# A change to a kernel

A Trainium2 kernel in raw Bass. Each change is traced through the code before it is run; then its result is given, and at the end why.

## The inputs

The reference program's inputs, by name, type and shape:

~~~text
x: float32 [16, 128, 256]
ctx_1024: float32 [16, 128, 256]
mask_Bx1xS2_ik1: int32 [16, 1, 128]
L0_ffn_in_proj_w: float32 [4, 768, 256]
L0_ffn_in_proj_b: float32 [4, 768]
L0_ffn_out_proj_w: float32 [4, 256, 256]
L0_ffn_out_proj_b: float32 [4, 256]
L0_ffn_ln1_w: float32 [4, 256]
L0_ffn_ln1_b: float32 [4, 256]
L0_ffn_lin1_w: float32 [4, 1024, 256]
L0_ffn_lin1_b: float32 [4, 1024]
L0_ffn_lin2_w: float32 [4, 256, 1024]
L0_ffn_lin2_b: float32 [4, 256]
L0_ffn_ln2_w: float32 [4, 256]
L0_ffn_ln2_b: float32 [4, 256]
L0_ffn_gate_w: float32 [4, 256]
L0_ffn_gate_b: float32 [4]
L1_xattn_Wq: float32 [256, 256]
L1_xattn_bq: float32 [256]
L1_xattn_Wk: float32 [256, 256]
L1_xattn_bk: float32 [256]
L1_xattn_Wv: float32 [256, 256]
L1_xattn_bv: float32 [256]
L1_xattn_Wo: float32 [256, 256]
L1_xattn_bo: float32 [256]
L1_ffn_index_b: int32 [512]
L1_ffn_index_t: int32 [512]
L1_ffn_sw1: float32 [128, 256]
L1_ffn_sb1: float32 [128]
L1_ffn_sw2: float32 [128, 256]
L1_ffn_sb2: float32 [128]
L1_ffn_sw3: float32 [256, 128]
L1_ffn_sb3: float32 [256]
L1_ffn_s_ln_g: float32 [128]
L1_ffn_s_ln_b: float32 [128]
L1_ffn_sg_w: float32 [1, 256]
L1_ffn_sg_b: float32 [1]
L1_ffn_eg_w: float32 [8, 256]
L1_ffn_eg_b: float32 [8]
L1_ffn_exp_bias: float32 [8]
L1_ffn_ew1: float32 [8, 128, 256]
L1_ffn_eb1: float32 [8, 128]
L1_ffn_ew2: float32 [8, 128, 256]
L1_ffn_eb2: float32 [8, 128]
L1_ffn_ew3: float32 [8, 256, 128]
L1_ffn_eb3: float32 [8, 256]
L1_ffn_sel_ln_g: float32 [128]
L1_ffn_sel_ln_b: float32 [128]
~~~

## The kernel

This version passes the check below. Parts that the changes do not touch are left out, as marked.

~~~python
import concourse.bass as bass
from concourse import mybir
from contextlib import ExitStack
B, S, D = 16, 128, 256
KC = D // 128
H, HD = 16, 16
E, TOPK = 4, 2
DFF = 1024
FC = DFF // 128
EM, HM, M = 8, 128, 512
MT = M // 128
UNITS = B * TOPK
# ... lines 13 to 17 left out
W_QKV, W_OUT, W_L1, W_L2 = 0, KC * 3 * D, KC * 4 * D, KC * 4 * D + KC * DFF
W_EXP = W_L2 + FC * D
W_ALL = E * W_EXP
# ... lines 21 to 32 left out
R_STAGE, R_TVEC, R_COMB = 0, 2 * TCH + 160, 2304
# ... lines 34 to 39 left out
B_QK = DFF
B_ALL = DFF + 2 * D
def encoder_kernel(nc, x_d, ctx_d, mask_d, w_d, wc_d, vec_d, vc_d, b1_d, gw_d, gb_d, tw_d, tvec_d, tg_d, tb_d,
# ... lines 43 to 47 left out
    ds = bass.ds
    stack = ExitStack()
    with stack:
        def sb(name, shape, dt=f32):
            return stack.enter_context(nc.sbuf_tensor(name, shape, dt))
        ps = stack.enter_context(nc.psum_tensor("ps", [128, 8, 512], f32))
        x = sb("x", [128, B * D])
        w_hi = sb("w_hi", [128, W_ALL], bf16)
        w_lo = sb("w_lo", [128, W_ALL], bf16)
        vec = sb("vec", [128, V_ALL])
        b1hl = sb("b1hl", [128, B_ALL], bf16)
# ... lines 59 to 91 left out
        xh = sb("xh", [128, KC, 128], bf16)
        xl = sb("xl", [128, KC, 128], bf16)
        h = sb("h", [128, DFF])
        hh = sb("hh", [128, FC, 128], bf16)
        hl = sb("hl", [128, FC, 128], bf16)
# ... lines 97 to 115 left out
        comb = vec[:, R_COMB:R_COMB + MT * 3 * D]
        rows = w_lo[:, W_ALL - 16 * M:].bitcast(f32).rearrange("p (k m) -> p k m", m=M)
# ... lines 118 to 121 left out
        def sem(name):
            return stack.enter_context(nc.semaphore(name))
        (x_in0, x_in1, x_in2, ctx_in00, ctx_in01, ctx_in10, ctx_in11, cst_in, kst_in, mask_in, w_in0, w_in1, vec_in, b1_in, gw_in, wc_in, vc_in,
         tvec_in) = (sem(n) for n in (
# ... lines 126 to 128 left out
        cst_ready, ones_ready, vones_ready, b1_zero, b1_hi, b1_ready, w_hi_ready, w_lo_ready, wc_hi_ready, wc_ready = (
            sem(n) for n in ("cst_ready", "ones_ready", "vones_ready", "b1_zero", "b1_hi", "b1_ready", "w_hi_ready",
                             "w_lo_ready", "wc_hi_ready", "wc_ready"))
        (a_stats, a_var, a_veps, a_rstd, a_q, a_T, a_hi, a_split, a_s, a_m01, a_neg, a_sm, a_sn, a_max, a_bias,
         a_p, a_pT, a_pTs, a_pv, a_rsum, a_keep, a_x, a_gstats, a_gvar, a_gveps, a_grstd, a_g, a_gm, a_gmean) = (
            sem("a_" + n) for n in ("stats", "var", "veps", "rstd", "q", "T", "hi", "split", "s", "m01", "neg", "sm",
                                    "sn", "max", "bias", "p", "pT", "pTs", "pv", "rsum", "keep", "x", "gstats", "gvar",
                                    "gveps", "grstd", "g", "gm", "gmean"))
        g_prod, g_log, g_fill, g_dve, g_exp, g_ready = (
            sem("g_" + n) for n in ("prod", "log", "fill", "dve", "exp", "ready"))
        (y_stats, y_var, y_veps, y_rstd, y_ready, yT_psum, yT_hi, yT_ready) = (
            sem("y_" + n) for n in ("stats", "var", "veps", "rstd", "ready", "T_psum", "T_hi", "T_ready"))
        (qk_psum, v_psum, v_sb, qkT_hi, qk_split, s_psum, m_max, m_hi, m_split, mT_psum, mT_sb, st_psum,
         pT_a, pT_b, oT_psum, oT_sb, o_row, o_rsum, o_sb, oo_psum, oo_hi, oo_split, proj_psum, ybo_ready) = (
            sem(n) for n in ("qk_psum", "v_psum", "v_sb", "qkT_hi", "qk_split", "s_psum", "m_max", "m_hi",
                             "m_split", "mT_psum", "mT_sb", "st_psum", "pT_a", "pT_b", "oT_psum", "oT_sb", "o_row",
                             "o_rsum", "o_sb", "oo_psum", "oo_hi", "oo_split", "proj_psum", "ybo_ready"))
# ... lines 146 to 162 stand in the diff
        d_xT, d_xhi, d_xsplit, d_gl, d_gb, d_ge, d_sel, d_diff, d_we, d_oT, d_oTs = (
            a_T, a_hi, a_split, a_s, a_bias, a_p, a_max, a_keep, a_pTs, a_pT, a_m01)
        d_bc, d_ohb, d_xm, d_h, d_e, d_var, d_veps, d_rstd, d_gn, d_gg, d_z, d_zT, d_zhi, d_zsplit, d_zm, d_o, d_fin = (
            a_pv, a_neg, a_gm, a_x, a_rsum, a_var, a_veps, a_rstd, a_q, a_g, a_sm, a_sn, a_gstats, a_gvar, a_grstd,
            a_gmean, a_gveps)
        C1, D1 = UNITS + 1, B + 1
        tg = sb("tg", [128, KC, EM + 1])
        tg_h = sb("tg_h", [128, KC, EM + 1], bf16)
        tg_l = sb("tg_l", [128, KC, EM + 1], bf16)
        tb = v[0:EM, :, :].rearrange("p h k -> p (h k)")
        ids = sb("ids", [128, 10, MT])
        gidx = sb("gidx", [128, MT], i32)
        sidx = sb("sidx", [128, MT], i32)
        dg = stage[:, 0, 0:9 * MT * (EM + 1)].rearrange("p (k t e) -> p k t e", k=9, t=MT)
        dsm = sb("dsm", [128, 8, MT])
        de = y2
        ohT = h[0:EM, 512:512 + M]
        ohTb = o[0:EM, :].bitcast(bf16)
        free = T_ALL
        ohb = w_hi[:, free:free + MT * EM * 128].rearrange("p (t e k) -> p t e k", t=MT, k=128)
        free += MT * EM * 128
        xm = w_hi[:, free:free + 2 * EM * 2 * KC * 128].rearrange("p (a e c k) -> p a e c k", a=2, e=EM, k=128)
        free += 2 * EM * 2 * KC * 128
        zm = w_hi[:, free:free + 2 * EM * 2 * 128].rearrange("p (a e c k) -> p a e c k", a=2, e=EM, k=128)
        xT = w_lo[:, T_ALL:T_ALL + MT * 2 * KC * 128].rearrange("p (t c k) -> p t c k", t=MT, k=128)
        zT = w_lo[:, T_ALL + 2048:T_ALL + 2560].rearrange("p (a c k) -> p a c k", a=2, k=128)
# ... lines 189 to 202 left out
        yca_hi, yca_lo = (ycT_hi, hh), (ycT_lo, hl)
        block = stack.enter_context(nc.Block())
        @block.sync
        def _(sp):
# ... lines 207 to 225 left out
            def bias_rows(e):
                sp.dma_start(vec[:, ds(e * V_EXP, V_EXP)],
                             vec_d[:, ds(e * V_EXP, V_EXP)].broadcast_to([128, V_EXP])).then_inc(vec_in, 16)
            def next_of_pair(i, parity, with_ctx):
                for j in range(2):
                    sp.wait_ge(w_lo_ready, i * 2 + (j + 1))
                    sp.dma_start(stage[:, j, :], w_d[:, ds(i * (2 * WCH) + (2 + j) * WCH, WCH)]).then_inc(
                        w_in1 if j else w_in0, 16)
                    if with_ctx:
                        sp.wait_ge(a_x, i * 2 + (j + 1))
                        sp.dma_start(ctx_a[parity][j], ctx_d[:, ds(i * (2 * D) + (4 + j) * D, D)]).then_inc(
# ... lines 237 to 249 left out
            sp.dma_start(ctxc[:, :], ctx_d[:, 0:D]).then_inc(c_ctx, 16)
            sp.wait_ge(yT_psum, B + 1)
            sp.dma_start(ctxc[:, :], ctx_d[:, D:2 * D]).then_inc(c_ctx, 16)
            sp.wait_ge(yT_psum, B + 2)
            sp.dma_start(ctxc[:, :], ctx_d[:, 2 * D:3 * D]).then_inc(c_ctx, 16)
            sp.wait_ge(y2_ready, UNITS)
            sp.dma_start(tstage[:, 0, :], tw_d[:, 0:TCH]).then_inc(tw_in0, 16)
            sp.dma_start(tstage[:, 1, :], tw_d[:, TCH:2 * TCH]).then_inc(tw_in1, 16)
# ... lines 258 to 262 left out
            def next_weights(c, j):
                sp.wait_ge(tw_lo, c - 1)
                sp.dma_start(tstage[:, j, :], tw_d[:, ds(c * TCH, TCH)]).then_inc(tw_in1 if j else tw_in0, 16)
            def next_context(b):
                sp.wait_ge(yT_psum, b + B)
                sp.dma_start(ctxc[:, :], ctx_d[:, ds(b * D, D)]).then_inc(c_ctx, 16)
            def put_tokens(b):
                sp.wait_ge(s_y, b + C1)
                sp.dma_start(comb_d[ds(b * S, S), 0:D], x[:, ds(b * D, D)]).then_inc(s_comb, 16)
                sp.dma_start(comb_d[ds(b * S, S), D:2 * D], t1[:, :]).then_inc(s_comb, 16)
            def put_shared(b):
                sp.wait_ge(s_sum, b + C1)
                sp.dma_start(shared_d[ds(b * S, S), :], acc[:, :]).then_inc(s_shared, 16)
                sp.dma_start(out[ds(b * S, S), :], fin[:, :]).then_inc(s_out, 16)
# ... lines 277 to 299 left out
            sp.wait_ge(s_comb, 16 * 2 * B)
            sp.wait_ge(s_shared, 16 * (B + 1))
            sp.wait_ge(s_out, 16 * (B + 1))
            sp.wait_ge(d_out, 16 * MT)
        @block.tensor
        def _(pe):
            mm = nc.tensor.matmul
            def transposed(src, bank, c0, n):
                for j in range(n):
                    last = nc.tensor.transpose(ps[:, bank, c0 + 128 * j:c0 + 128 * (j + 1)], src(j), ident)
                return last
            def split_products(dst, lhs_hi, lhs_lo, rhs_hi, rhs_lo, chunks, first=True, final=True):
                for j in range(chunks):
                    mm(dst, lhs_hi(j), rhs_hi(j), start=(first and j == 0), stop=False)
                    mm(dst, lhs_lo(j), rhs_hi(j), start=False, stop=False)
                    last = mm(dst, lhs_hi(j), rhs_lo(j), start=False, stop=(final and j == chunks - 1))
# ... lines 316 to 318 left out
            def gate_means(i):
                for j in range(2):
                    pe.wait_ge(a_g, i * 2 + (j + 1))
                    for c in range(KC):
                        last = mm(ps[:, 4 * j + 3, c:c + 1], tg2[j][:, 128 * c:128 * c + 128], ones[:, 0:1],
                                  start=True, stop=True)
                    last.then_inc(a_gm, 1)
            def pair(i, parity, gate, turn):
                n = [i * 2 + (j + 1) for j in range(2)]
                ctx = ctx_a[parity]
                for j in range(2):
# ... lines 330 to 332 left out
                    transposed(lambda c: ctx[j][:, 128 * c:128 * c + 128], 4 * j, 256, KC).then_inc(a_T, 1)
# ... lines 334 to 338 left out
                if gate is not None:
                    gate_means(gate)
# ... lines 341 to 343 left out
                for j in range(2):
                    pe.wait_ge(a_pTs, n[j])
                    if gate is not None:
                        pe.wait_ge(a_gmean, gate * 2 + (j + 1))
                    mm(ps[:, 4 * j + 3, 0:D], h[:, 512 + 128 * j:640 + 128 * j], ctx[j],
# ... lines 349 to 356 left out
            for c in range(KC):
                last = mm(ps[:, 5, 0:B * E], ones[:, :], gprod[:, c, :, :].rearrange("p b e -> p (b e)"),
                          start=(c == 0), stop=(c == KC - 1))
            last.then_inc(g_log, 1)
            def dense(bank, count):
                for _ in range(count):
                    mm(ps[:, bank, :], identb[:, :], kst[:, 0:512], start=True, stop=True)
            def prep(k, with_ctx, bank=4):
                pe.wait_ge(y_ready, k + 1)
                last = transposed(lambda c: y[:, 128 * c:128 * c + 128], bank, 0, KC)
                if with_ctx:
                    pe.wait_ge(c_ctx, (k - (B - 1)) * 16)
                    last = transposed(lambda c: ctxc[:, 128 * c:128 * c + 128], bank, 256, KC)
                last.then_inc(yT_psum, 1)
            def w_of(base, wh, wl, off, stride, width):
                return (lambda c: wh[:, ds(base + off + c * stride, width)],
                        lambda c: wl[:, ds(base + off + c * stride, width)])
            def row_of(e):
                return kst[:, ds(e + K_ROW, 1)].broadcast_to([128, 128])
            def projection_qk(n, k, base, e):
                pe.wait_ge(yT_ready, k + 1)
                for j in range(4):
                    dst = ps[:, 4, 128 * j:128 * j + 128]
                    mm(dst, b1hl[:, B_QK + 128 * j:B_QK + 128 * j + 128], row_of(e), start=True, stop=False)
                    for c in range(KC):
                        src = KC + c if base is None and j >= 2 else c
                        off = W_QKV + c * 3 * D + 128 * j
                        if base is None:
                            w1, w2 = wc_hi[:, off:off + 128], wc_lo[:, off:off + 128]
                        else:
                            w1, w2 = w_hi[:, ds(base + off, 128)], w_lo[:, ds(base + off, 128)]
                        mm(dst, w1, ycT_hi[:, src, :], start=False, stop=False)
                        mm(dst, w1, ycT_lo[:, src, :], start=False, stop=False)
                        last = mm(dst, w2, ycT_hi[:, src, :], start=False, stop=(c == KC - 1))
                last.then_inc(qk_psum, 1)
            def projection_v(n, base):
                if not isinstance(n, int) or n > 1:
                    pe.wait_ge(res1, n - 1)
                w = w_of(0, wc_hi, wc_lo, W_QKV + 2 * D, 3 * D, D) if base is None else w_of(
                    base, w_hi, w_lo, W_QKV + 2 * D, 3 * D, D)
                s0 = KC if base is None else 0
                split_products(ps[:, 5, 0:D], lambda c: ycT_hi[:, s0 + c, :], lambda c: ycT_lo[:, s0 + c, :], *w,
                               KC).then_inc(v_psum, 1)
            def scores(n, causal):
                pe.wait_ge(qkT_hi, n + 1)
                if causal:
                    for g in range(4):
                        mm(ps[:, g, :], identb[:, :], causb[:, 0:1, :].broadcast_to([128, 4, 128]),
                           start=True, stop=False)
                for c in range(KC):
                    for g in range(4):
                        r = slice(32 * g, 32 * g + 32)
                        last = mm(att[:, g, 2 * c:2 * c + 2, :], qh[r, c, :], khm[r, c, :, :],
# ... lines 410 to 415 left out
            def scores_T(n, causal):
                pe.wait_ge(qk_split, n + 1)
                pe.wait_ge(mT_sb, n + 1)
                if causal:
                    for g in range(4):
                        mm(ps[:, g, :], identb[:, :], causb[:, 1:2, :].broadcast_to([128, 4, 128]),
                           start=True, stop=False)
                for c in range(KC):
                    for s in range(2):
                        terms = ((khm, qh), (khm, ql), (klm, qh), (None, None))
                        for k, (kt, qt) in enumerate(terms):
                            for g in range(4):
# ... lines 428 to 431 left out
                                last = mm(att[:, g, 2 * c + s, :], lhs, rhs, start=(not causal and k == 0), stop=stop)
                            if 4 * (2 * c + s) + k == 15:
                                last.then_inc(st_psum, 1)
            def values(n, bank):
                pe.wait_ge(v_sb, n + 1)
                for g in range(4):
# ... lines 438 to 441 left out
                    for c in range(KC):
                        for s in range(2):
                            hd = head(g, c, s)
                            a, j = hd // 4, hd % 4
                            last = mm(ps[32 * j:32 * j + 32, bank, 128 * a:128 * a + 128], v[:, hd, :],
# ... lines 447 to 450 left out
                transposed(lambda a: oT[:, a, :], bank, 0, 4).then_inc(o_row, 1)
            def o_transposes(n, m):
                pe.wait_ge(o_sb, n + 1)
                if m is not None:
                    pe.wait_ge(v_sb, m + 1)
                transposed(lambda c: o[:, 128 * c:128 * c + 128], 5, 256, KC).then_inc(oo_psum, 1)
            def out_proj(n, base):
                pe.wait_ge(oo_split, n + 1)
                w = w_of(0, wc_hi, wc_lo, W_OUT, D, D) if base is None else w_of(base, w_hi, w_lo, W_OUT, D, D)
                split_products(ps[:, 5, 0:D], lambda c: ooh[:, c, :], lambda c: ool[:, c, :], *w,
                               KC).then_inc(proj_psum, 1)
            def x1_transposes(n):
                pe.wait_ge(x1_ready, n + 1)
                transposed(lambda c: x1[:, 128 * c:128 * c + 128], 6, 0, KC).then_inc(x1T_psum, 1)
            def hidden(n, half, base, e):
                if half == 0:
# ... lines 467 to 488 stand in the diff
                if j0 == 4:
                    pe.wait_ge(hl_b, n + 1)
                last = split_products(ps[:, 7, 0:D], lambda j: hh[:, j0 + j, :], lambda j: hl[:, j0 + j, :],
                                      lambda j: w_hi[:, ds(base + (W_L2 + (j0 + j) * D), D)],
                                      lambda j: w_lo[:, ds(base + (W_L2 + (j0 + j) * D), D)],
                                      j1 - j0, first=(j0 == 0), final=(j1 == FC))
                if j1 == FC:
                    last.then_inc(ff_psum, 1)
            def expert(u):
                return pe.value_load(chosen[0:1, ds(u, 1)], min_val=0, max_val=E - 1)
            def weights_of(u):
                e = expert(u)
                return e * W_EXP, e
            def places(u):
                known = {}
                def place(j):
                    if j not in known:
                        known[j] = weights_of(u[j])
                    return known[j]
                return place
            def block(u, j, k, place, next_k, causal_n=False, causal_m=False):
                n, m = u[j], u[j + 1]
                f = u[j - 1] if j > 0 else None
                m_base, m_e = (None, E) if causal_m else place(j + 1)
                if f is not None:
                    place(j - 1)
                if not causal_n:
# ... lines 516 to 532 stand in the diff
                o_transposes(n, m)
                scores(m, causal_m)
                if f is not None:
                    second(f, 0, 4, place(j - 1)[0])
                out_proj(n, None if causal_n else place(j)[0])
                if f is not None:
                    second(f, 4, FC, place(j - 1)[0])
                if next_k is not None:
                    pe.wait_ge(yT_ready, next_k + 1)
                if f is not None:
                    dense(6, 2)
                shift_transpose(m)
                if f is not None:
                    dense(6, 1)
            pe.wait_ge(g_ready, 1)
            pe.wait_ge(w_lo_ready, B)
            pe.wait_ge(w_hi_ready, B)
# ... lines 550 to 571 left out
            def sh_transposes(f):
                pe.wait_ge(s_y, f + C1)
                transposed(lambda c: t1[:, 128 * c:128 * c + 128], 7, 0, KC).then_inc(s_yT, 1)
            def sh_hidden(f):
                pe.wait_ge(s_ysplit, f + C1)
                split_products(ps[:, 7, 256:256 + 2 * HM], lambda c: xh[:, c, :], lambda c: xl[:, c, :],
                               *w_of(0, w_hi, w_lo, T_S12, 2 * HM, 2 * HM), KC).then_inc(s_h, 1)
            def sh_z(g):
                pe.wait_ge(s_z, g + C1)
                transposed(lambda c: h[:, 512:512 + HM], 6, 256, 1).then_inc(s_zT, 1)
            def sh_out(g):
                pe.wait_ge(s_zsplit, g + C1)
                split_products(ps[:, 6, 0:D], lambda c: hh[:, 0, :], lambda c: hl[:, 0, :],
                               *w_of(0, w_hi, w_lo, T_S3, D, D), 1).then_inc(s_o, 1)
            def block_c(b, parts, first_weights=False):
# ... lines 587 to 594 left out
                if "att" in parts:
                    if "sh2" in parts and not (isinstance(b, int) and b == 2):
                        pe.wait_ge(s_sh, b + (C1 - 3))
                    values(n, 6)
                if "sh1" in parts:
                    if first_weights:
                        pe.wait_ge(tw_lo, 2)
                        pe.wait_ge(tw_hi, 2)
# ... lines 603 to 610 left out
                if "next" in parts and "sh1" in parts:
                    pe.wait_ge(s_hb, b + (C1 - 1))
# ... lines 613 to 621 left out
                if "next" in parts:
                    if "prep" in parts:
                        pe.wait_ge(yT_ready, b + (B + 3))
                    if "sh1" in parts:
                        pe.wait_ge(s_hb, b + (C1 - 1))
# ... lines 627 to 636 left out
            pe.wait_ge(tw_lo, B)
            pe.wait_ge(tw_hi, B)
            pe.wait_ge(d_gather, 16 * MT)
            for t in range(MT):
                last = transposed(lambda c: comb[:, t * 3 * D + D + 128 * c:t * 3 * D + D + 128 * c + 128], 4 + t // 2,
# ... lines 642 to 657 left out
            def choice(t):
                if t > 0:
                    pe.wait_ge(d_ohb, D1 + t - 1)
                for e in range(EM):
                    last = mm(ps[:, 6 + e // 4, 128 * (e % 4):128 * (e % 4) + 128],
# ... lines 663 to 665 left out
            def chosen_products(dst, bias, t, masked, chunks, w0, stride):
                mm(dst, ohT[:, 128 * t:128 * t + 128], bias, start=True, stop=False)
                for e in range(EM):
                    for c in range(chunks):
                        w = slice(w0 + c * stride + D * e, w0 + c * stride + D * e + D)
                        mm(dst, masked[:, e, c, :], w_hi[:, w], start=False, stop=False)
                        mm(dst, masked[:, e, chunks + c, :], w_hi[:, w], start=False, stop=False)
                        last = mm(dst, masked[:, e, c, :], w_lo[:, w], start=False, stop=(e == EM - 1 and c == chunks - 1))
# ... lines 674 to 693 left out
        def _(act):
            A = nc.scalar.activation
            def copy(dst, src):
                return nc.scalar.copy(dst, src)
            act.wait_ge(cst_in, 16)
            copy(identb[:, :], ident)
            def pair(i):
                n = [i * 2 + (j + 1) for j in range(2)]
                for j in range(2):
                    act.wait_ge(a_T, n[j])
                    copy(yca_hi[j][:, 0:4, :], ps[:, 4 * j, :].rearrange("p (c k) -> p c k", k=128)).then_inc(a_hi, 1)
                act.wait_ge(w_in0, i * 16 + 16)
                copy(w_hi[:, ds(i * (2 * WCH), WCH)], stage[:, 0, :]).then_inc(w_hi_ready, 1)
                for j in range(2):
                    act.wait_ge(a_bias, n[j])
                    A(ta[j][:, 0:128], ta[j][:, 128:256], ACT.Exp, bias=mx[:, 8 * j + 1:8 * j + 2], scale=SCALE_A,
                      accum_out=mx[:, 8 * j + 2:8 * j + 3]).then_inc(a_p, 1)
                for j in range(2):
                    act.wait_ge(a_pT, n[j])
                    copy(h[:, 512 + 128 * j:640 + 128 * j], ps[:, 4 * j + 2, 0:128]).then_inc(a_pTs, 1)
                act.wait_ge(w_in1, i * 16 + 16)
                copy(w_hi[:, ds(i * (2 * WCH) + WCH, WCH)], stage[:, 1, :]).then_inc(w_hi_ready, 1)
            pair(0)
            act.wait_ge(kst_in, 16)
            copy(kst[:, :], kraw).then_inc(cst_ready, 1)
# ... lines 719 to 722 left out
            for c0, width, rows_f in b1f:
                last = copy(b1hl[0:NROW, c0:c0 + width], rows_f)
# ... lines 725 to 727 left out
            copy(wc_hi, wc_raw).then_inc(wc_hi_ready, 1)
            act.wait_ge(g_dve, 2)
            A(gl[:, 2, :], gl[:, 1, :], ACT.Exp).then_inc(g_exp, 1)
            def prep(k, n, bank=4):
                act.wait_ge(yT_psum, k + 1)
                copy(ycT_hi[:, 0:n, :], ps[:, bank, 0:128 * n].rearrange("p (c k) -> p c k", k=128)).then_inc(yT_hi, 1)
            def qk_hi(n):
                act.wait_ge(qk_psum, n + 1)
                copy(qh[:, :, :], ps[:, 4, 0:D].rearrange("p (c k) -> p c k", k=128))
                kk = ps[:, 4, D:2 * D].rearrange("p (c k) -> p c k", k=128)
                for s in range(2):
                    last = A(khm[:, :, s, :], kk, ACT.Copy, scale=mask_eo[s])
                last.then_inc(qkT_hi, 1)
            def shift(n):
                act.wait_ge(mT_psum, n + 1)
                copy(mT[:, :], ps[:, 4, 0:64].bitcast(bf16)).then_inc(mT_sb, 1)
            def exps(n):
                act.wait_ge(st_psum, n + 1)
                for a, done in ((0, pT_a), (1, pT_b)):
                    A(pT[:, 8 * a:8 * a + 8, :].rearrange("p h q -> p (h q)"),
                      ps[:, 2 * a:2 * a + 2, :].rearrange("p g k -> p (g k)"), ACT.Exp, scale=SCALE_H).then_inc(done, 1)
            def o_evict(n, bank=0):
                act.wait_ge(oT_psum, n + 1)
                copy(oT[:, :, :], ps[:, bank, :].rearrange("p (a q) -> p a q", q=128)).then_inc(oT_sb, 1)
            def oo(n):
                act.wait_ge(oo_psum, n + 1)
                copy(ooh[:, :, :], ps[:, 5, D:2 * D].rearrange("p (c k) -> p c k", k=128)).then_inc(oo_hi, 1)
            def x1_hi(n):
                act.wait_ge(x1T_psum, n + 1)
# ... lines 757 to 767 stand in the diff
                exps(n)
                if f is not None:
                    relu(f, 0)
                if m is not None:
                    qk_hi(m)
# ... lines 773 to 784 stand in the diff
            qk_hi(0)
            shift(0)
            block(0, 1, None, 1)
            block(1, 2, 0, None)
            with act.Fori(1, B - 1) as b:
                block(b * 2, b * 2 + 1, (b - 1) * 2 + 1, b + 1)
                block(b * 2 + 1, b * 2 + 2, b * 2, None)
            block(UNITS - 2, UNITS - 1, UNITS - 3, B, 2 * KC)
            block(UNITS - 1, UNITS, UNITS - 2, B + 1, 2 * KC)
            block(UNITS, UNITS + 1, UNITS - 1, B + 2, 2 * KC)
            def tw(c, turn, j):
                act.wait_ge(tw_in1 if j else tw_in0, turn * 16)
                copy(w_hi[:, ds(c * TCH, TCH)], tstage[:, j, :]).then_inc(tw_hi, 1)
            def sh_y(f):
                act.wait_ge(s_yT, f + C1)
                copy(xh[:, :, :], ps[:, 7, 0:D].rearrange("p (c k) -> p c k", k=128)).then_inc(s_yhi, 1)
            def sh_e(f):
                act.wait_ge(s_hb, f + C1)
                A(de[:, 0:HM], h[:, 0:HM], ACT.Exp, scale=-1.0).then_inc(s_e, 1)
            def sh_zhi(g):
                act.wait_ge(s_zT, g + C1)
                copy(hh[:, 0, :], ps[:, 6, 256:256 + HM]).then_inc(s_zhi, 1)
# ... lines 807 to 837 left out
            copy(tg_h[:, :, :], tg[:, :, :]).then_inc(tg_hi, 1)
            for i in range(2):
                act.wait_ge(d_xT, D1 + i)
                copy(xT[:, 2 * i:2 * i + 2, 0:KC, :],
                     ps[:, 4 + i, :].rearrange("p (t c k) -> p t c k", t=2, k=128)).then_inc(d_xhi, 1)
            act.wait_ge(d_gb, D1)
            A(dg[:, 1, :, :], dg[:, 0, :, :], ACT.Exp, scale=-1.0).then_inc(d_ge, 1)
            act.wait_ge(d_oT, D1)
            copy(ohTb, ps[0:EM, 4, :]).then_inc(d_oTs, 1)
            copy(ohT, ps[0:EM, 4, :]).then_inc(d_oTs, 1)
            act.wait_ge(d_diff, D1)
            A(dsm[:, 4, :], dsm[:, 3, :], ACT.Exp, scale=-1.0).then_inc(d_we, 1)
            def choice(t):
                act.wait_ge(d_bc, D1 + t)
                copy(ohb[:, t, :, :], ps[:, 6:8, :].rearrange("p a (e k) -> p (a e) k", k=128)).then_inc(d_ohb, 1)
            def hidden_exp(t):
                act.wait_ge(d_h, D1 + t)
                copy(qk[:, 256 * (t % 2):256 * (t % 2) + 256], ps[:, t % 2, 0:2 * HM])
                A(de[:, HM * (t % 2):HM * (t % 2) + HM], ps[:, t % 2, 0:HM], ACT.Exp, scale=-1.0).then_inc(d_e, 1)
            def z_hi(t):
                act.wait_ge(d_zT, D1 + t)
                copy(zT[:, t % 2, 0, :], ps[:, 4 + t % 2, 0:HM]).then_inc(d_zhi, 1)
# ... lines 860 to 863 left out
        def _(dve):
            tt, ts, stt, cp = (nc.vector.tensor_tensor, nc.vector.tensor_scalar, nc.vector.scalar_tensor_tensor,
# ... lines 866 to 872 left out
            def normalized(dst, src, i):
                return ts(dst, src, mv[:, i, 0:1], rs[:, i, :], ALU.subtract, ALU.mult)
            nc.vector.memset(ones[:, :], 1.0).then_inc(ones_ready, 1)
            nc.vector.memset(junk[:, 0:1], 0.0).then_inc(s_shared, 16)
            nc.vector.memset(junk[:, 1:2], 0.0).then_inc(s_out, 16)
            dve.wait_ge(s_shared, 16)
            dve.wait_ge(s_out, 16)
            dve.wait_ge(x_in0, 16)
            def tokens_of(i):
                return [x[:, ds(i * (2 * D) + j * D, D)] for j in range(2)]
# ... lines 883 to 885 left out
            def pair_tokens(i):
# ... lines 887 to 889 left out
                for j in range(2):
                    m01, neg = h[:, 256 * j:256 * j + S], h[:, 256 * j + S:256 * j + 2 * S]
                    mi = mask_i[:, ds(i * (2 * S) + j * S, S)]
                    ts(m01, mi, 0.0, None, ALU.not_equal).then_inc(a_m01, 1)
                    dve.wait_ge(a_m01, i * 2 + (j + 1))
                    ts(neg, m01, 1.0, -NEG / SCALE_A, ALU.subtract, ALU.mult).then_inc(a_neg, 1)
# ... lines 896 to 899 left out
            def gate_means(i):
                for j in range(2):
                    dve.wait_ge(a_gm, i * 2 + (j + 1))
                    ts(gmean[:, :, ds(i * 2 + j, 1)], ps[:, 4 * j + 3, 0:KC].rearrange("p (c o) -> p c o", o=1), 1.0 / S,
                       None, ALU.mult).then_inc(a_gmean, 1)
            def pair(i, gate, following):
                n = [i * 2 + (j + 1) for j in range(2)]
                xb = tokens_of(i)
                for j in range(2):
                    dve.wait_ge(a_hi, n[j])
                    tt(yca_lo[j][:, 0:4, :], ps[:, 4 * j, :].rearrange("p (c k) -> p c k", k=128),
                       yca_hi[j][:, 0:4, :], ALU.subtract).then_inc(a_split, 1)
                if gate is not None:
                    gate_tokens(gate)
# ... lines 914 to 928 left out
                if gate is not None:
                    gate_means(gate)
# ... lines 931 to 938 left out
                for j in range(2):
                    dve.wait_ge(a_keep, n[j])
                    dve.wait_ge(a_pv, n[j])
                    stt(xb[j], ps[:, 4 * j + 3, 0:D], mx[:, 8 * j + 4:8 * j + 5], xb[j], ALU.mult, ALU.add).then_inc(a_x, 1)
# ... lines 943 to 967 left out
            nc.vector.memset(b1hl[:, :], 0.0).then_inc(b1_zero, 1)
            dve.wait_ge(b1_hi, 1)
            for c0, width, rows_f in b1f:
                tt(b1hl[32:32 + NROW, c0:c0 + width], rows_f, b1hl[0:NROW, c0:c0 + width],
                   ALU.subtract).then_inc(b1_ready, 1)
# ... lines 973 to 987 left out
            g_link(tt(be(1), be(0), per_b(0), ALU.subtract))
# ... lines 989 to 1022 left out
            def y_low(k, n, bank=4):
                dve.wait_ge(yT_hi, k + 1)
                tt(ycT_lo[:, 0:n, :], ps[:, bank, 0:128 * n].rearrange("p (c k) -> p c k", k=128), ycT_hi[:, 0:n, :],
                   ALU.subtract).then_inc(yT_ready, 1)
            def bias_v(n, t, base):
# ... lines 1028 to 1030 left out
                tt(v[:, :, 0:HD], ps[:, 5, 0:D].rearrange("p (h d) -> p h d", d=HD),
                   t[:, ds(base + (V_QKV + 2 * D), D)].rearrange("p (h d) -> p h d", d=HD), ALU.add).then_inc(v_sb, 1)
            def qk_low(n):
                dve.wait_ge(qkT_hi, n + 1)
                tt(ql[:, :, :], ps[:, 4, 0:D].rearrange("p (c k) -> p c k", k=128), qh[:, :, :], ALU.subtract)
                kk = ps[:, 4, D:2 * D].rearrange("p (c k) -> p c k", k=128)
                for s in range(2):
                    last = stt(klm[:, :, s, :], kk, mask_eo[s], khm[:, :, s, :], ALU.mult, ALU.subtract)
                last.then_inc(qk_split, 1)
            def maxima(n):
# ... lines 1041 to 1047 left out
                tt(mtile[:, :, 1, :], many, mtile[:, :, 0, :], ALU.subtract).then_inc(m_split, 1)
# ... lines 1049 to 1055 left out
            def o_low(n):
                dve.wait_ge(oo_hi, n + 1)
                tt(ool[:, :, :], ps[:, 5, D:2 * D].rearrange("p (c k) -> p c k", k=128), ooh[:, :, :],
                   ALU.subtract).then_inc(oo_split, 1)
            def sum1(n, slot):
                dve.wait_ge(proj_psum, n + 1)
                dve.wait_ge(ybo_ready, n + 1)
                tt(t1[:, :], ps[:, 5, 0:D], ybo[:, slot, :], ALU.add).then_inc(res1, 1)
                dve.wait_ge(res1, n + 1)
                stats(t1[:, :], 1, n, l1_stats, l1_var)
            def norm1(n):
                dve.wait_ge(l1_rstd, n + 1)
                if not isinstance(n, int) or n > 0:
                    dve.wait_ge(x1b_ready, n)
                normalized(x1[:, :], t1[:, :], 1).then_inc(l1_xn, 1)
            def x1_low(n):
                dve.wait_ge(x1T_hi, n + 1)
                tt(xl[:, :, :], ps[:, 6, 0:D].rearrange("p (c k) -> p c k", k=128), xh[:, :, :],
# ... lines 1074 to 1081 stand in the diff
                tt(t2[:, :], ps[:, 7, 0:D], x1b[:, :], ALU.add).then_inc(res2, 1)
                dve.wait_ge(res2, n + 1)
                stats(t2[:, :], 2, n, l2_stats, l2_var)
            def norm2(n):
                dve.wait_ge(l2_rstd, n + 1)
                normalized(y2[:, :], t2[:, :], 2).then_inc(l2_xn, 1)
            def add_expert(n, xb):
                dve.wait_ge(y2_ready, n + 1)
                stt(xb, y2[:, :], gate_w[:, ds(n, 1)], xb, ALU.mult, ALU.add).then_inc(x_acc, 1)
            def expert(u):
                return dve.value_load(chosen[0:1, ds(u, 1)], min_val=0, max_val=E - 1)
            def at(b):
                return x[:, ds(b * D, D)]
            def block(n, slot, m, f, add, next_k, next_x, causal_m=False):
                vm = (vc, 0) if causal_m else (vec, expert(m) * V_EXP)
                if next_k is not None:
                    y_stats_of(next_x, next_k)
# ... lines 1099 to 1129 left out
            def sh_y(b):
                dve.wait_ge(s_rstd, b + C1)
                if not isinstance(b, int) or b > 0:
                    dve.wait_ge(s_comb, b * 32)
                normalized(t1[:, :], at(b), 1).then_inc(s_y, 1)
            def sh_low(f):
                dve.wait_ge(s_yhi, f + C1)
                tt(xl[:, :, :], ps[:, 7, 0:D].rearrange("p (c k) -> p c k", k=128), xh[:, :, :],
                   ALU.subtract).then_inc(s_ysplit, 1)
            def sh_bias(f):
                dve.wait_ge(s_h, f + C1)
                tt(h[:, 0:2 * HM], ps[:, 7, 256:256 + 2 * HM], tvec[:, U_S12:U_S12 + 2 * HM], ALU.add).then_inc(s_hb, 1)
            def sh_gated(f):
                dve.wait_ge(s_e, f + C1)
                ts(de[:, HM:2 * HM], de[:, 0:HM], 1.0, None, ALU.add).then_inc(s_e1, 1)
                dve.wait_ge(s_e1, f + C1)
                nc.vector.reciprocal(de[:, 0:HM], de[:, HM:2 * HM]).then_inc(s_r, 1)
                dve.wait_ge(s_r, f + C1)
# ... lines 1148 to 1154 stand in the diff
                normalized(h[:, 2 * HM:3 * HM], h[:, 3 * HM:4 * HM], 2).then_inc(s_gn, 1)
            def sh_zlow(g):
                dve.wait_ge(s_zhi, g + C1)
                tt(hl[:, 0, :], ps[:, 6, 256:256 + HM], hh[:, 0, :], ALU.subtract).then_inc(s_zsplit, 1)
            def sh_sum(g):
                dve.wait_ge(s_o, g + C1)
                dve.wait_ge(s_shared, g * 16 + 16)
                tt(acc[:, :], ps[:, 6, 0:D], tvec[:, U_S3:U_S3 + D], ALU.add).then_inc(s_sh, 1)
            def block_c(b, parts):
                n = b + UNITS
                if "prep" in parts:
                    y_stats_of(at(b + 2), b + (B + 2))
                if "sh1" in parts:
                    sh_low(b - 1)
                if "next" in parts:
                    bias_v(n + 1, vc, 0)
                if "prep" in parts:
# ... lines 1172 to 1250 left out
            tt(tg_l[:, :, :], tg[:, :, :], tg_h[:, :, :], ALU.subtract).then_inc(tg_split, 1)
            for i in range(2):
                dve.wait_ge(d_xhi, D1 + i)
                tt(xT[:, 2 * i:2 * i + 2, KC:2 * KC, :], ps[:, 4 + i, :].rearrange("p (t c k) -> p t c k", t=2, k=128),
                   xT[:, 2 * i:2 * i + 2, 0:KC, :], ALU.subtract).then_inc(d_xsplit, 1)
# ... lines 1256 to 1279 left out
            tt(dsm[:, 3, :], dg[:, 3, :, 0], dsm[:, 2, :], ALU.subtract).then_inc(d_diff, 1)
# ... lines 1281 to 1303 left out
            def mask_z(t):
                dve.wait_ge(d_zhi, D1 + t)
                tt(zT[:, t % 2, 1, :], ps[:, 4 + t % 2, 0:HM], zT[:, t % 2, 0, :], ALU.subtract).then_inc(d_zsplit, 1)
# ... lines 1307 to 1310 left out
            def final(t):
                shared = (t2, acc)[t % 2]
                if t == 0:
                    dve.wait_ge(d_gshared, 16 * MT)
                link(stt(shared[:, :], comb[:, t * 3 * D + 2 * D:(t + 1) * 3 * D], dsm[:, 4, t:t + 1],
                         comb[:, t * 3 * D:t * 3 * D + D], ALU.mult, ALU.add))
                dve.wait_ge(d_o, D1 + t)
                stt(finD[:, t * D:(t + 1) * D], ps[:, 2 + t % 2, 0:D], dsm[:, 5, t:t + 1], shared[:, :],
# ... lines 1319 to 1323 left out
            def last_of_equal(t):
                i_link(stt(row_tmp, row_key, ids[:, 4, t:t + 1], pos, ALU.is_equal, ALU.mult))
# ... lines 1326 to 1340 left out
        def _(pool):
# ... lines 1342 to 1354 left out
            def weights_low(i, j):
                pool.wait_ge(w_hi_ready, i * 2 + (j + 1))
                tt(w_lo[:, ds(i * (2 * WCH) + j * WCH, WCH)], stage[:, j, :], w_hi[:, ds(i * (2 * WCH) + j * WCH, WCH)],
                   ALU.subtract).then_inc(w_lo_ready, 1)
# ... lines 1359 to 1372 left out
            tt(wc_lo, wc_raw, wc_hi, ALU.subtract).then_inc(wc_ready, 1)
            def expert(u):
                return pool.value_load(chosen[0:1, ds(u, 1)], min_val=0, max_val=E - 1)
            def at(b):
                return x[:, ds(b * D, D)]
            def y_bias(u, k, slot, base):
# ... lines 1379 to 1381 left out
                tt(ybo[:, slot, :], y[:, :], vec[:, ds(base + V_OUT, D)], ALU.add).then_inc(ybo_ready, 1)
            def affine1(n, base):
                rstd(1, n + 1, l1_var, l1_veps, l1_rstd)
                pool.wait_ge(l1_xn, n + 1)
                tt(x1[:, :], x1[:, :], vec[:, ds(base + V_G1, D)], ALU.mult).then_inc(l1_g, 1)
                pool.wait_ge(l1_g, n + 1)
                tt(x1[:, :], x1[:, :], vec[:, ds(base + V_B1, D)], ALU.add).then_inc(x1_ready, 1)
            def x1_bias(n, base):
                pool.wait_ge(x1_ready, n + 1)
                tt(x1b[:, :], x1[:, :], vec[:, ds(base + V_L2, D)], ALU.add).then_inc(x1b_ready, 1)
            def affine2(n, base):
                pool.wait_ge(l2_xn, n + 1)
                tt(y2[:, :], y2[:, :], vec[:, ds(base + V_G2, D)], ALU.mult).then_inc(l2_g, 1)
                pool.wait_ge(l2_g, n + 1)
                tt(y2[:, :], y2[:, :], vec[:, ds(base + V_B2, D)], ALU.add).then_inc(y2_ready, 1)
            def y_root(k):
                rstd(0, k + 1, y_var, y_veps, y_rstd)
            def block(n, f, bn, bf, next_k):
# ... lines 1400 to 1402 left out
                if f is not None:
                    rstd(2, f + 1, l2_var, l2_veps, l2_rstd)
# ... lines 1405 to 1434 left out
            rstd(1, C1, s_var, s_veps, s_rstd)
            rstd(2, UNITS, l2_var, l2_veps, l2_rstd)
            affine2(UNITS - 1, bs[2])
            def tw(c, j):
                pool.wait_ge(tw_hi, c + 1)
                tt(w_lo[:, ds(c * TCH, TCH)], tstage[:, j, :], w_hi[:, ds(c * TCH, TCH)], ALU.subtract).then_inc(tw_lo, 1)
            def sh_affine(f):
                pool.wait_ge(s_gn, f + C1)
                tt(h[:, 512:512 + HM], h[:, 2 * HM:3 * HM], tvec[:, U_SG:U_SG + HM], ALU.mult).then_inc(s_gg, 1)
                pool.wait_ge(s_gg, f + C1)
                tt(h[:, 512:512 + HM], h[:, 512:512 + HM], tvec[:, U_SB:U_SB + HM], ALU.add).then_inc(s_z, 1)
            def sh_sum(g):
                pool.wait_ge(s_sh, g + C1)
                pool.wait_ge(s_out, g * 16 + 16)
                tt(fin[:, :], acc[:, :], at(g), ALU.add).then_inc(s_sum, 1)
            def block_c(b, parts, weights):
# ... lines 1451 to 1456 left out
                if "sh1" in parts:
                    rstd(2, b + (C1 - 1), s_gvar, s_gveps, s_grs)
                if "att" in parts:
                    rstd(1, b + C1, s_var, s_veps, s_rstd)
# ... lines 1461 to 1471 left out
            def gather(c0, c1, rows_d, done):
                for t in range(MT):
                    nc.gpsimd.indirect_dma_start(out=comb[:, t * 3 * D + c0:t * 3 * D + c1], out_offset=None,
# ... lines 1475 to 1477 left out
            pool.wait_ge(s_comb, 16 * 2 * B)
# ... lines 1479 to 1482 left out
            pool.wait_ge(s_shared, 16 * (B + 1))
# ... lines 1484 to 1494 left out
            pool.wait_ge(s_out, 16 * (B + 1))
# ... lines 1496 to 1524 left out
def kernel(**inputs):
# ... lines 1526 to 1540 left out
    b1 = cat([cat([f0["lin1_b"], f0["in_proj_b"][:, :2 * D]], axis=1),
              cat([np.zeros(DFF, np.float32), at["bq"], at["bk"]])[None, :]])
# ... lines 1543 to 1550 left out
    arrays = {
        "x": tokens(a["x"]), "ctx": tokens(a["ctx_1024"]), "mask": a["mask_Bx1xS2_ik1"].reshape(1, B * S),
# ... lines 1553 to 1562 left out
    comb = nc.dram_tensor("comb", (B * S, 2 * D), mybir.dt.float32, kind="Internal").ap()
    shared = nc.dram_tensor("shared", (B * S, D), mybir.dt.float32, kind="Internal").ap()
    encoder_kernel(nc, *args, out, comb, shared)
    r = run_bass_kernel_spmd(nc, [arrays], core_ids=[0])
    return np.asarray(r.results[0]["out"]).reshape(B, S, D)
~~~

## The check

Each version is built for the chip and then run in the instruction-level simulator with its race detector on. The run must end, and the outputs must be finite and agree with the reference within bounds. A version can fail by a data race, a semaphore race, a deadlock, NaN or inf, wrong values, a read of memory that it has not written, or a refusal by the build. The simulator fills memory that was never written with NaN and refuses most reads of bytes that still belong to an earlier tile.

## Change 1, to the kernel above

~~~diff
--- before.py
+++ after.py
@@ -146,17 +146,17 @@
         (res1, l1_stats, l1_var, l1_veps, l1_rstd, l1_xn, l1_g, x1_ready, x1b_ready) = (
             sem(n) for n in ("res1", "l1_stats", "l1_var", "l1_veps", "l1_rstd", "l1_xn", "l1_g", "x1_ready",
                              "x1b_ready"))
-        (x1T_psum, x1T_hi, x1T_split, h_a, h_b, h_sb_a, h_sb_b, hT_a, hT_b, hh_a, hh_b, hl_a, hl_b, ff_psum,
+        (x1T_psum, x1T_hi, x1T_split, h_a, h_b, hh_a, hh_b, hl_a, hl_b, ff_psum,
          res2, l2_stats, l2_var, l2_veps, l2_rstd, l2_xn, l2_g, y2_ready, x_acc) = (
-            sem(n) for n in ("x1T_psum", "x1T_hi", "x1T_split", "h_a", "h_b", "h_sb_a", "h_sb_b", "hT_a", "hT_b",
+            sem(n) for n in ("x1T_psum", "x1T_hi", "x1T_split", "h_a", "h_b",
                              "hh_a", "hh_b", "hl_a", "hl_b", "ff_psum", "res2", "l2_stats", "l2_var", "l2_veps",
                              "l2_rstd", "l2_xn", "l2_g", "y2_ready", "x_acc"))
-        c_ctx, tw_in0, tw_in1, tw_hi, tw_lo, s_comb, s_shared, s_out = (
-            sem("c_" + n) for n in ("ctx", "tw_in0", "tw_in1", "tw_hi", "tw_lo", "comb", "shared", "out"))
+        c_ctx, tw_in0, tw_in1, tw_hi, tw_lo, s_comb, s_shared, s_out, s_gate = (
+            sem("c_" + n) for n in ("ctx", "tw_in0", "tw_in1", "tw_hi", "tw_lo", "comb", "shared", "out", "gate"))
         s_stats, s_var, s_veps, s_rstd, s_y, s_yT, s_yhi, s_ysplit, s_h, s_hb, s_e, s_e1, s_r, s_a = (
-            l1_stats, l1_var, l1_veps, l1_rstd, l1_xn, x1T_psum, x1T_hi, x1T_split, h_a, h_sb_a, h_b, h_sb_b, l1_g, hT_a)
+            l1_stats, l1_var, l1_veps, l1_rstd, l1_xn, x1T_psum, x1T_hi, x1T_split, h_a, hl_b, h_b, x1b_ready, l1_g, x_acc)
         s_g, s_gst, s_gvar, s_gveps, s_grs, s_gn, s_gg, s_z, s_zT, s_zhi, s_zsplit, s_o, s_sh, s_sum = (
-            hT_b, l2_stats, l2_var, l2_veps, l2_rstd, l2_xn, l2_g, y2_ready, hh_b, hh_a, hl_a, ff_psum, res2, x1_ready)
+            s_gate, l2_stats, l2_var, l2_veps, l2_rstd, l2_xn, l2_g, y2_ready, hh_b, hh_a, hl_a, ff_psum, res2, x1_ready)
         tg_in, tb_in, idx_in, row_in, tg_hi, tg_split, d_gidx, d_sidx, d_idx, d_gather, d_gshared, d_chain, d_out = (
             sem("d_" + n) for n in ("tg_in", "tb_in", "idx_in", "row_in", "tg_hi", "tg_split", "gidx", "sidx", "idx", "gather", "gshared",
                                     "chain", "out"))
@@ -467,22 +467,20 @@
                     pe.wait_ge(x1T_hi, n + 1)
                     if not isinstance(n, int) or n > 0:
                         pe.wait_ge(res2, n)
-                dst = ps[:, 7 - half, :]
-                def w(t, c):
-                    return t[:, ds(base + (W_L1 + 512 * half) + c * DFF, 512)]
-                mm(dst, row_of(e), b1hl[:, 512 * half:512 * half + 512], start=True, stop=False)
-                for c in range(KC):
-                    mm(dst, xh[:, c, :], w(w_hi, c), start=False, stop=False)
-                    mm(dst, xh[:, c, :], w(w_lo, c), start=False, stop=False)
+                def w(t, c, j):
+                    return t[:, ds(base + (W_L1 + 512 * half + 128 * j + c * DFF), 128)]
+                def dst(j):
+                    return ps[:, 7 - half, 128 * j:128 * j + 128]
                 if half == 0:
                     pe.wait_ge(x1T_split, n + 1)
-                for c in range(KC):
-                    last = mm(dst, xl[:, c, :], w(w_hi, c), start=False, stop=(c == KC - 1))
+                for j in range(4):
+                    b0 = 512 * half + 128 * j
+                    mm(dst(j), b1hl[:, b0:b0 + 128], row_of(e), start=True, stop=False)
+                    for c in range(KC):
+                        mm(dst(j), w(w_hi, c, j), xh[:, c, :], start=False, stop=False)
+                        mm(dst(j), w(w_hi, c, j), xl[:, c, :], start=False, stop=False)
+                        last = mm(dst(j), w(w_lo, c, j), xh[:, c, :], start=False, stop=(c == KC - 1))
                 last.then_inc(h_b if half else h_a, 1)
-            def hidden_T(n, half):
-                pe.wait_ge(h_sb_b if half else h_sb_a, n + 1)
-                transposed(lambda j: h[:, 512 * half + 128 * j:512 * half + 128 * j + 128], 7 - half, 0,
-                           4).then_inc(hT_b if half else hT_a, 1)
             def second(n, j0, j1, base):
                 if j0 == 0:
                     pe.wait_ge(hl_a, n + 1)
@@ -516,17 +514,15 @@
                     place(j)
                 scores_T(n, causal_n)
                 projection_qk(m, k, m_base, m_e)
+                if f is not None:
+                    x1_transposes(f)
                 projection_v(m, m_base)
                 if f is not None:
-                    x1_transposes(f)
                     hidden(f, 0, *place(j - 1))
                 values(n, 0)
                 if f is not None:
                     hidden(f, 1, *place(j - 1))
                 o_rows(n, 1)
-                if f is not None:
-                    hidden_T(f, 0)
-                    hidden_T(f, 1)
                 if next_k is not None:
                     pe.wait_ge(qk_split, m + 1)
                     prep(next_k, isinstance(next_k, int) and next_k >= B)
@@ -757,11 +753,8 @@
                 copy(xh[:, :, :], ps[:, 6, 0:D].rearrange("p (c k) -> p c k", k=128)).then_inc(x1T_hi, 1)
             def relu(n, half):
                 act.wait_ge(h_b if half else h_a, n + 1)
-                A(h[:, 512 * half:512 * half + 512], ps[:, 7 - half, :], ACT.Relu).then_inc(h_sb_b if half else h_sb_a, 1)
-            def h_hi(n, half):
-                act.wait_ge(hT_b if half else hT_a, n + 1)
-                copy(hh[:, 4 * half:4 * half + 4, :], ps[:, 7 - half, :].rearrange("p (c k) -> p c k", k=128)).then_inc(
-                    hh_b if half else hh_a, 1)
+                A(hh[:, 4 * half:4 * half + 4, :], ps[:, 7 - half, :].rearrange("p (c k) -> p c k", k=128),
+                  ACT.Relu).then_inc(hh_b if half else hh_a, 1)
             def block(n, m, f, next_k, tiles=KC):
                 if f is not None:
                     x1_hi(f)
@@ -773,12 +766,9 @@
                 o_evict(n)
                 if f is not None:
                     relu(f, 1)
-                    h_hi(f, 0)
                 if next_k is not None:
                     prep(next_k, tiles)
                 oo(n)
-                if f is not None:
-                    h_hi(f, 1)
                 if m is not None:
                     shift(m)
             prep(0, KC)
@@ -1074,8 +1064,8 @@
                    ALU.subtract).then_inc(x1T_split, 1)
             def h_low(n, half):
                 dve.wait_ge(hh_b if half else hh_a, n + 1)
-                tt(hl[:, 4 * half:4 * half + 4, :], ps[:, 7 - half, :].rearrange("p (c k) -> p c k", k=128),
-                   hh[:, 4 * half:4 * half + 4, :], ALU.subtract).then_inc(hl_b if half else hl_a, 1)
+                stt(hl[:, 4 * half:4 * half + 4, :], ps[:, 7 - half, :].rearrange("p (c k) -> p c k", k=128), 0.0,
+                    hh[:, 4 * half:4 * half + 4, :], ALU.max, ALU.subtract).then_inc(hl_b if half else hl_a, 1)
             def sum2(n):
                 dve.wait_ge(ff_psum, n + 1)
                 dve.wait_ge(x1b_ready, n + 1)
@@ -1148,7 +1138,7 @@
                 tt(h[:, 2 * HM:3 * HM], h[:, 0:HM], de[:, 0:HM], ALU.mult).then_inc(s_a, 1)
                 dve.wait_ge(s_a, f + C1)
                 tt(h[:, 3 * HM:4 * HM], h[:, 2 * HM:3 * HM], h[:, HM:2 * HM], ALU.mult).then_inc(s_g, 1)
-                dve.wait_ge(s_g, f + C1)
+                dve.wait_ge(s_g, f + 1)
                 stats(h[:, 3 * HM:4 * HM], 2, f + UNITS, s_gst, s_gvar)
             def sh_gnorm(f):
                 dve.wait_ge(s_grs, f + C1)
~~~

### Trace

1. Hunks in order.
 - Semaphores: `h_sb_a, h_sb_b, hT_a, hT_b` go and `s_gate` is new. `s_hb` becomes `hl_b`, `s_e1` becomes `x1b_ready`, `s_a` becomes `x_acc`, `s_g` becomes `s_gate`.
 - PE `hidden`: operands swapped, four 128-column groups in bank `7 - half`; `hidden_T` removed.
 - PE `block`: `x1_transposes(f)` moves ahead of `projection_v(m)`; the `hidden_T` calls go.
 - ACT: `relu` writes `hh` directly from PSUM and increments `hh_a/hh_b`; `h_hi` and its calls go.
 - DVE `h_low`: `stt` with `max 0.0`, then subtract.
 - DVE `sh_gated`: the wait on `s_g` becomes `f + 1`.

2. Names. The first tuple unpacks 10 + 9 = 19 names, and its strings number 5 + 5 + 9 = 19. The second has 9 names and 9 strings. Three fewer semaphores in all.

3. Shapes in `hidden`. `mm(dst(j), b1hl[:, b0:b0+128], row_of(e))` has a stationary [K, 128 features] and a moving [K, 128 tokens], so the output is feature by token, the form `projection_qk` uses for its own bias. `w(w_hi, c, j)` is [128 inputs, 128 features] and `xh[:, c, :]` is [128 inputs, 128 tokens], so the output is again feature by token. For half=1, j=3, c=1 the offset is W_L1 + 512 + 384 + 1024 = W_L1 + 1920, and 128 columns end at W_L1 + 2048 = W_L1 + KC·DFF, inside the block. The bias columns for that j are 896 to 1023, below DFF. The products hi·xh, hi·xl and lo·xh are the same three as before.

4. Do four `start=True` groups in one bank spoil each other? The Trainium skill's PSUM page says a first matmul clears the written bits of the whole bank in its quadrants, but not the data. Group j=0 ends with c=1 before j=1 starts, and nothing later accumulates into columns 0:128. At j=3 the three earlier groups keep their data with bits cleared. Values survive.

5. `relu` reads `ps[:, 7 - half, :]` as (c k) and writes `hh[:, 4*half:4*half+4, :]`, so chunk c holds feature chunk 4·half + c. `second` uses `hh[:, j0 + j, :]` as stationary against `W_L2 + (j0 + j) * D`: feature contraction, token output. This matches what the transposes used to deliver. Bias and Relu are both applied once.

6. `h_low` computes max(ps, 0) − hh, where hh is max(ps, 0) rounded to bf16. For a negative input both are 0. Operands: one PSUM input, one SBUF input, an immediate, SBUF output. The PSUM page allows VectorE one tensor input from PSUM, and there is only one.

7. Can `relu(f, 0)` overwrite `hh` while `second(f-1)` still reads it? `relu` waits `h_a` at f+1. That increment follows `pe.wait_ge(res2, n)` with n=f, and `res2` = f comes from `sum2(f-1)`, which waited `ff_psum`. For f=0 the earlier user of `hh` is `yca_hi[1]`, read by PE's attention products long before on the in-order PE queue. For f=31 the chain reads `res2` ≥ 31. The same chain covers `hl`, since `h_low` waits for `hh`.

8. Banks 6 and 7 now. `hidden(f, 1)` overwrites bank 6, from which `x1_hi` and `x1_low` read columns 0:256. `hidden(f, 0)` waits `x1T_split` before any matmul, and `x1T_split` follows `x1T_hi`, so both readers are done. `second(f, 0, 4)` writes bank 7 after `hl_a`, which implies `relu(f,0)` and `h_low(f,0)` finished. `second(f, 4, FC)` waits `hl_b`, hence `dense(6, 2)` and the next `x1_transposes` find bank 6 released. No engine pair meets in a bank.

9. The moved `x1_transposes(f)`: does it deadlock? It waits `x1_ready` at f+1, which needs `norm1(f)` on DVE. If DVE had `bias_v(m)` ahead of `norm1(f)`, it would wait for `v_psum` of the projection now placed later. The DVE block body is left out, but the rest can be deduced. `bias_v(m)` overwrites the single `v` that `values(n, 0)` reads. In the passing version `values(n, 0)` follows `hidden(f, 0)` on PE, and that waits `x1T_split` from `x1_low(f)`. A race-free `bias_v(m)` must come after `values(n, 0)`, so `x1_low(f)` and `norm1(f)` already precede it on DVE. The `v_psum` reader printed is only `bias_v`. The cycle does not form.

10. The other guard carried along: `projection_v(m)` waits `res1` at m−1 = n itself, so bank 5 remains protected. `x1_transposes` writes bank 6, whose last users were this queue's `dense` and readers closed in step 8.

11. Other waits lost with `hidden_T` and `h_hi`. ACT order is now `x1_hi(f)`, `exps`, `relu(f,0)`, `qk_hi(m)`, `o_evict(n)`, `relu(f,1)`, `prep`, `oo`, `shift`. PE order is `hidden(f,0)`, `values`, `hidden(f,1)`, `o_rows`. `relu(f,1)` waits for `h_b`, issued after `values`, which needs `exps` only. `hh_a` and `hh_b` rise earlier than before, so DVE waits can only be met sooner.

12. Reused counters, units 0 to 31 give 32 each, C1 = 33.
 - `hl_b`: `h_low(0..31, 1)` gives 32; `sh_bias(0)` makes 33, and `sh_e(0)` waits 33. PE's `b + (C1 - 1)` at b=1 waits 33. Both incrementers are DVE.
 - `x1b_ready`: Pool's `x1_bias` gives 32, then DVE's `s_e1` gives 33. Could DVE increment before Pool's last? `sum2(31)` on DVE waits `x1b_ready` 32 first, so the order holds provided `sum2(31)` precedes the shared part, as `s_stats`-style reuse of `res2` for `s_sh` already requires.
 - `x_acc`: `add_expert` gives 32, then `s_a` on the same DVE queue; the wait is 33 for f=0 and 48 for f=15.
 - `s_gate`: fresh, f=0 waits 1, f=15 waits 16, one increment each.

13. `h` is no longer written by ACT in the expert phase. The next writer is `sh_bias` at columns 0:256, then `sh_gated` and `sh_gnorm` at 256:512, then Pool at 512:640. Earlier readers are the pair phase's masks and `a_pTs` products and the gate phase's `gl`, `gprod` and `gs`, finished before `g_ready` and 32 units of chained waits. No one reads relu output from `h` now: `hidden_T` was the only such reader printed.

14. Forecast: no fault follows. The riskiest new access is the `relu` write into `hh`, closed by `pe.wait_ge(res2, n)` ahead of `h_a`; the moved transposes rest on a DVE order that is inferred. Left-out tail lines with waits on the reused semaphores are the remaining doubt.

Verdict before the run: it passes the check (chance of passing: 87 in 100).

### Result

The version passed the check. It also gave the right result on a Trainium2 chip.

## Why change 1 passed

A near version deadlocked:

~~~text
DeadlockException: Deadlock detected!
simulate(): machine quiescent with 22 timeline(s) still parked — deadlock:
  core 0 I-194: parked on SemWait { wait: SyncWait { sync_type: semaphore, id: 200, ant_name: Some("l1_xn"), wait_mode: sem_ge_imm, wait_value: Some(34), wait_reg: None }, receive_overhead_ns: 0 }
  core 0 I-4338: parked on SemWait { wait: SyncWait { sync_type: semaphore, id: 209, ant_name: Some("h_sb_a"), wait_mode: sem_ge_imm, wait_value: Some(33), wait_reg: None }, receive_overhead_ns: 29 }
[cut]
~~~

From that version to this one:

~~~diff
--- before.py
+++ after.py
@@ -147,15 +147,15 @@
             sem(n) for n in ("res1", "l1_stats", "l1_var", "l1_veps", "l1_rstd", "l1_xn", "l1_g", "x1_ready",
                              "x1b_ready"))
-        (x1T_psum, x1T_hi, x1T_split, h_a, h_b, h_sb_a, h_sb_b, hT_a, hT_b, hh_a, hh_b, hl_a, hl_b, ff_psum,
+        (x1T_psum, x1T_hi, x1T_split, h_a, h_b, hh_a, hh_b, hl_a, hl_b, ff_psum,
          res2, l2_stats, l2_var, l2_veps, l2_rstd, l2_xn, l2_g, y2_ready, x_acc) = (
-            sem(n) for n in ("x1T_psum", "x1T_hi", "x1T_split", "h_a", "h_b", "h_sb_a", "h_sb_b", "hT_a", "hT_b",
+            sem(n) for n in ("x1T_psum", "x1T_hi", "x1T_split", "h_a", "h_b",
                              "hh_a", "hh_b", "hl_a", "hl_b", "ff_psum", "res2", "l2_stats", "l2_var", "l2_veps",
                              "l2_rstd", "l2_xn", "l2_g", "y2_ready", "x_acc"))
-        c_ctx, tw_in0, tw_in1, tw_hi, tw_lo, s_comb, s_shared, s_out = (
-            sem("c_" + n) for n in ("ctx", "tw_in0", "tw_in1", "tw_hi", "tw_lo", "comb", "shared", "out"))
+        c_ctx, tw_in0, tw_in1, tw_hi, tw_lo, s_comb, s_shared, s_out, s_gate = (
+            sem("c_" + n) for n in ("ctx", "tw_in0", "tw_in1", "tw_hi", "tw_lo", "comb", "shared", "out", "gate"))
         s_stats, s_var, s_veps, s_rstd, s_y, s_yT, s_yhi, s_ysplit, s_h, s_hb, s_e, s_e1, s_r, s_a = (
-            l1_stats, l1_var, l1_veps, l1_rstd, l1_xn, x1T_psum, x1T_hi, x1T_split, h_a, h_sb_a, h_b, h_sb_b, l1_g, hT_a)
+            l1_stats, l1_var, l1_veps, l1_rstd, l1_xn, x1T_psum, x1T_hi, x1T_split, h_a, hl_b, h_b, x1b_ready, l1_g, x_acc)
         s_g, s_gst, s_gvar, s_gveps, s_grs, s_gn, s_gg, s_z, s_zT, s_zhi, s_zsplit, s_o, s_sh, s_sum = (
-            hT_b, l2_stats, l2_var, l2_veps, l2_rstd, l2_xn, l2_g, y2_ready, hh_b, hh_a, hl_a, ff_psum, res2, x1_ready)
+            s_gate, l2_stats, l2_var, l2_veps, l2_rstd, l2_xn, l2_g, y2_ready, hh_b, hh_a, hl_a, ff_psum, res2, x1_ready)
         tg_in, tb_in, idx_in, row_in, tg_hi, tg_split, d_gidx, d_sidx, d_idx, d_gather, d_gshared, d_chain, d_out = (
             sem("d_" + n) for n in ("tg_in", "tb_in", "idx_in", "row_in", "tg_hi", "tg_split", "gidx", "sidx", "idx", "gather", "gshared",
@@ -1139,5 +1139,5 @@
                 dve.wait_ge(s_a, f + C1)
                 tt(h[:, 3 * HM:4 * HM], h[:, 2 * HM:3 * HM], h[:, HM:2 * HM], ALU.mult).then_inc(s_g, 1)
-                dve.wait_ge(s_g, f + C1)
+                dve.wait_ge(s_g, f + 1)
                 stats(h[:, 3 * HM:4 * HM], 2, f + UNITS, s_gst, s_gvar)
             def sh_gnorm(f):
~~~

Most exposed is the move of shared-phase handshakes to other counters. The code's rule decides it: a wait of `f + C1`, with C1 = 33, works only on a semaphore the expert phase has already raised by UNITS = 32. Deleting `hidden_T` and the old `relu` target removes all 32 earlier increments of `h_sb_a`, `h_sb_b`, `hT_a` and `hT_b`.

The near version still used `h_sb_a` as `s_hb`. Its first `sh_bias` raises that to 1, while `sh_e(0)` waits 33. The message shows exactly `h_sb_a` with `wait_value: Some(33)`. I-4338 is likely that wait. The `l1_xn` wait of 34 is `s_y` at b = 1, a token the stalled pipeline never reaches, so likely a consequence.

Here `s_hb` is `hl_b`, `s_e1` is `x1b_ready` and `s_a` is `x_acc`. Each still gets one increment per unit, 32 in all, so the first shared increment makes 33. `s_g` takes the fresh `s_gate`, and its wait drops to `f + 1`: 1 for the first token, 16 for the last.

The written-bit risk also closes: the four bank groups run one after another, and the Trainium skill's PSUM page says `start` clears bits, not data.

The trace in hindsight. The forecast was right. Step 12 decided it: 32 expert increments, then 33, on three reused counters, and a fresh one from 1. Step 11 is false where it says `values` "needs `exps` only": `values` also has `pe.wait_ge(v_sb, n + 1)`. Step 12 likens the case to "`s_stats`-style reuse of `res2`", but `s_stats` is `l1_stats`; `res2` is `s_sh`. Step 9 inferred the left-out DVE order from the single `v` buffer, and step 12 assumed `sum2(31)` precedes the shared part; the pass settles that neither led to a failure in the simulator.

To carry over. When a change deletes a semaphore's increments in one phase, find every alias of it in later phases and recount the starting value that their wait offsets assume. Move the alias to a counter with the same history, or rebase the wait.
